# A change to a kernel

A Trainium2 kernel in Tile. Each change is traced through the code before it is run; then its result is given, and at the end why.

## The inputs

From the reference program:

~~~python
kernel_name = 'mk_xattn_ffn_d1_seqx_r4_ed9e60'
~~~

The reference program's inputs, by name, type and shape:

~~~text
x: float32 [2, 1024, 256]
ctx_1024: float32 [2, 154, 256]
L0_xattn_Wq: float32 [16, 256, 16]
L0_xattn_bq: float32 [16, 16]
L0_xattn_Wk: float32 [16, 256, 16]
L0_xattn_bk: float32 [16, 16]
L0_xattn_Wv: float32 [16, 256, 16]
L0_xattn_bv: float32 [16, 16]
L0_xattn_Wo: float32 [256, 256]
L0_xattn_bo: float32 [256]
L0_ffn_router_w: float32 [8, 256]
L0_ffn_w1: float32 [8, 1024, 256]
L0_ffn_w2: float32 [8, 256, 1024]
~~~

## The kernel

This version passes the check below.

~~~python
from contextlib import ExitStack
import concourse.bass as bass
import concourse.tile as tile
from concourse import mybir
from concourse._compat import with_exitstack
from concourse.masks import make_identity
F32 = mybir.dt.float32
AF = mybir.ActivationFunctionType
ALU = mybir.AluOpType
AX = mybir.AxisListType
PSUM = bass.MemoryType.PSUM
P = 128
B, S, D = 2, 1024, 256
H, DK = 16, 16
SC = 154
KC = SC // 2
E, FF, TOPK = 8, 1024, 2
EPS = 1e-5
NT = B * S // P
TB = 4
NB = NT // TB
DC = D // P
HC = FF // P
HPC = P // DK
NR = B * S
RPT = NR // P
LAST = E * RPT
NJ = TOPK * NR // P + E - 1
FULL = {n: TOPK * n * TB - E + 1 for n in (2, 3, 4)}
NOBODY = 1 << 20
I32 = mybir.dt.int32
QJ = 4
QG = H // QJ
QR = P // QJ
SM = P
SX = SC - P
@with_exitstack
def kernel_body(
    ctx: ExitStack,
    tc: tile.TileContext,
    x: bass.AP,
    cx: bass.AP,
    wq: bass.AP,
    wk: bass.AP,
    wv: bass.AP,
    wo: bass.AP,
    bq: bass.AP,
    bk: bass.AP,
    bv: bass.AP,
    bo: bass.AP,
    rw: bass.AP,
    w1: bass.AP,
    w2: bass.AP,
    out: bass.AP,
):
    nc = tc.nc
    const = ctx.enter_context(tc.tile_pool(name="const", bufs=1))
    work = ctx.enter_context(tc.tile_pool(name="work", bufs=2))
    ps = ctx.enter_context(tc.tile_pool(name="ps", bufs=2, space=PSUM))
    def ps_two(name):
        return ps.tile([P, 2, 512], F32, tag="two", name=name, bufs=2)
    def ps_one(shape, name):
        return ps.tile(shape, F32, tag="one", name=name, bufs=3)
    def ps_y(shape, name):
        return ps.tile(shape, F32, tag="y", name=name, bufs=1)
    def temp(shape, name):
        return work.tile(shape, F32, tag="et", name=name, bufs=4)
    cx_sb = temp([P, B, D], "cx_sb")
    cxr_sb = temp([SX, B, D], "cxr_sb")
    rows = cx.rearrange("(b s) d -> s b d", b=B)
    nc.sync.dma_start(out=cx_sb, in_=rows[0:SM])
    nc.sync.dma_start(out=cxr_sb, in_=rows[SM:SC])
    x_sb = []
    for n in range(NB):
        t = const.tile([P, TB, D], F32, name=f"x_sb{n}")
        x_sb.append(t)
    def load_x(n):
        rows = x[n * TB * P : (n + 1) * TB * P, :]
        nc.sync.dma_start(out=x_sb[n], in_=rows.rearrange("(i p) d -> p i d", p=P))
    def load(ap, shape, name):
        t = const.tile(shape, F32, name=name)
        nc.sync.dma_start(out=t, in_=ap)
        return t
    wk_sb = temp([P, DC, D], "wk_sb")
    nc.sync.dma_start(out=wk_sb, in_=wk)
    load_x(0)
    bkp = const.tile([P, QG], F32, name="bkp")
    bqp = const.tile([P, QG], F32, name="bqp")
    nc.vector.memset(bkp, 0.0)
    nc.vector.memset(bqp, 0.0)
    for src, dst in ((bk, bkp), (bq, bqp)):
        for j in range(QJ):
            for half in range(QG // DC):
                r = (half * QJ + j) * DK
                nc.sync.dma_start(
                    out=dst[j * QR : j * QR + DK, half : QG : QG // DC], in_=src[r : r + DK, :]
                )
    wv_sb = work.tile([P, DC, D], F32, tag="er", name="wv_sb", bufs=1)
    nc.sync.dma_start(out=wv_sb, in_=wv)
    wq_sb = temp([P, DC, D], "wq_sb")
    nc.sync.dma_start(out=wq_sb, in_=wq)
    bv_sb = load(bv.partition_broadcast(P), [P, D], "bv_sb")
    for n in range(1, NB):
        load_x(n)
    wop = const.tile([P, DC, D], F32, name="wop")
    for j in range(QJ):
        for gg in range(2):
            r = (gg * QJ + j) * DK
            nc.sync.dma_start(
                out=wop[j * QR + gg * DK : j * QR + (gg + 1) * DK, :, :], in_=wo[r : r + DK, :, :]
            )
    bo_sb = load(bo.partition_broadcast(P), [P, D], "bo_sb")
    rw_sb = load(rw, [P, DC, E], "rw_sb")
    ident = const.tile([P, P], F32, name="ident")
    make_identity(nc, ident)
    below = const.tile([P, P], F32, name="below")
    nc.gpsimd.memset(below, 1.0)
    nc.gpsimd.affine_select(
        out=below, in_=below, compare_op=ALU.is_gt, fill=0.0, base=0,
        pattern=[[1, P]], channel_multiplier=-1,
    )
    ones = const.tile([P, P], F32, name="ones")
    nc.gpsimd.memset(ones, 1.0)
    tok = const.tile([P, NT], I32, name="tok")
    nc.gpsimd.iota(tok, pattern=[[P, NT]], base=0, channel_multiplier=1)
    first = const.tile([P, E], F32, name="first")
    nc.gpsimd.iota(
        first, pattern=[[NR, E]], base=0, channel_multiplier=0,
        allow_small_or_imprecise_dtypes=True,
    )
    before = const.tile([P, E, E], F32, name="before")
    nc.gpsimd.memset(before, 1.0)
    nc.gpsimd.affine_select(
        out=before, in_=before, compare_op=ALU.is_gt, fill=0.0, base=0,
        pattern=[[1, E], [-1, E]], channel_multiplier=0,
    )
    upto = const.tile([P, E, E], F32, name="upto")
    nc.gpsimd.memset(upto, 1.0)
    nc.gpsimd.affine_select(
        out=upto, in_=upto, compare_op=ALU.is_ge, fill=0.0, base=0,
        pattern=[[1, E], [-1, E]], channel_multiplier=0,
    )
    many = const.tile([1, 2, RPT], F32, name="many")
    for k, base in enumerate((1, P)):
        nc.gpsimd.iota(
            many[:, k, :], pattern=[[P, RPT]], base=base, channel_multiplier=0,
            allow_small_or_imprecise_dtypes=True,
        )
    jth = const.tile([1, NJ], F32, name="jth")
    nc.gpsimd.iota(
        jth, pattern=[[1, NJ]], base=0, channel_multiplier=0,
        allow_small_or_imprecise_dtypes=True,
    )
    eps_sb = const.tile([P, 1], F32, name="eps_sb")
    nc.gpsimd.memset(eps_sb, EPS)
    dram = ctx.enter_context(tc.tile_pool(name="dram", bufs=1, space=bass.MemoryType.DRAM))
    x2n_d = dram.tile([NR, D], F32, name="x2n_d")
    tab_d = dram.tile([(LAST + 1) * P, 2], F32, name="tab_d")
    nobody = work.tile([P, LAST + 1, 2], F32, tag="hT", name="nobody")
    nc.gpsimd.memset(nobody, 0.0)
    nc.gpsimd.memset(nobody.bitcast(I32)[:, :, 0:1], NOBODY)
    nc.sync.dma_start(out=tab_d.rearrange("(p a) c -> p a c", p=P), in_=nobody)
    w2_sb = const.tile([P, E, HC * D], F32, name="w2_sb")
    def load_w2(e):
        nc.sync.dma_start(out=w2_sb[:, e, :], in_=w2[e].rearrange("p h d -> p (h d)"))
    def moments(mv, i, src):
        st = work.tile([P, nc.vector.BN_STATS_DIM], F32, tag="st", name="st", bufs=4)
        nc.vector.bn_stats(out=st, in_=src)
        nc.vector.bn_aggr(out=mv[:, i, :], in_=st)
    def inverse_deviation(mv, n, name):
        sd = work.tile([P, n], F32, tag=f"sd{name}", name=f"sd{name}")
        nc.scalar.activation(sd, mv[:, :, 1], AF.Sqrt, bias=eps_sb)
        r = work.tile([P, n], F32, tag=f"rs{name}", name=f"rs{name}")
        nc.vector.reciprocal(r, sd)
        return r
    def normalized(eng, src, mv, r, i):
        xn = work.tile([P, D], F32, tag="xn", name="xn", bufs=4)
        eng.tensor_scalar(
            xn, src, mv[:, i, 0:1], r[:, i : i + 1], ALU.subtract, ALU.mult
        )
        return xn
    mv1 = const.tile([P, NT, 2], F32, name="mv1")
    def first_norm(n):
        for i in range(TB):
            moments(mv1, n * TB + i, x_sb[n][:, i, :])
        return inverse_deviation(mv1[:, n * TB : (n + 1) * TB, :], TB, f"a{n}")
    wqp = const.tile([P, DC, QG, QJ, QR], F32, name="wqp")
    wkp = work.tile([P, DC, QG, QJ, QR], F32, tag="hT", name="wkp")
    for eng, src, dst in ((nc.vector, wk_sb, wkp), (nc.gpsimd, wq_sb, wqp)):
        eng.memset(dst, 0.0)
        for dc in range(DC):
            eng.tensor_copy(
                dst[:, dc, :, :, 0:DK],
                src[:, dc, :].rearrange("p (g j k) -> p g j k", g=QG, j=QJ),
            )
    mark = const.tile([P, 1], F32, name="mark")
    nc.vector.tensor_reduce(out=mark, in_=ident[:, DK::QR], axis=AX.X, op=ALU.add)
    nc.vector.tensor_scalar(bkp, bkp, mark, None, ALU.add)
    nc.vector.tensor_scalar(bqp, bqp, DK**-0.5, None, ALU.mult)
    cxT = work.tile([P, DC, B, SC], F32, tag="u", name="cxT", bufs=1)
    for dc in range(DC):
        tp = ps_one([P, B, SC], f"tpc{dc}")
        for b in range(B):
            cols = slice(dc * P, (dc + 1) * P)
            nc.tensor.transpose(tp[:, b, 0:SM], cx_sb[:, b, cols], ident)
            nc.tensor.transpose(tp[:, b, SM:SC], cxr_sb[:, b, cols], ident[:SX, :SX])
        nc.vector.tensor_copy(cxT[:, dc], tp)
    kaug = const.tile([P, B, QG, SC], F32, name="kaug")
    for g in range(QG):
        kp = ps_one([P, B, SC], f"kp{g}")
        for dc in range(DC):
            nc.tensor.matmul(
                kp, wkp[:, dc, g].rearrange("p j k -> p (j k)"), cxT[:, dc],
                start=dc == 0, stop=dc == DC - 1,
            )
        nc.scalar.activation(kaug[:, :, g, :], kp, AF.Identity, bias=bkp[:, g : g + 1])
    krem = const.tile([P, B, QG, QJ, QR], F32, name="krem")
    nc.gpsimd.memset(krem, 0.0)
    for j in range(QJ):
        r = slice(j * QR, (j + 1) * QR)
        for b in range(B):
            nc.gpsimd.tensor_copy(krem[r, b, :, j, 0:SX], kaug[r, b, :, SM:SC])
    vaug = const.tile([P, B, QG, QJ, QR], F32, name="vaug")
    nc.gpsimd.memset(vaug, 1.0)
    vrem = const.tile([P, B, QG, QJ, QR], F32, name="vrem")
    nc.gpsimd.memset(vrem, 0.0)
    cxrT = work.tile([P, DC, B, QJ, QR], F32, tag="w", name="cxrT", bufs=1)
    nc.gpsimd.memset(cxrT, 0.0)
    for b in range(B):
        for dc in range(DC):
            nc.vector.tensor_copy(
                cxrT[:, dc, b, :, 0:SX],
                cxT[:, dc, b, SM:SC].unsqueeze(1).to_broadcast([P, QJ, SX]),
            )
    bv_v = bv_sb.rearrange("p (g j k) -> p g j k", g=QG, j=QJ)
    for b in range(B):
        vp = ps_one([P, D], f"vp{b}")
        for dc in range(DC):
            nc.tensor.matmul(
                vp, cxT[:, dc, b, 0:SM], wv_sb[:, dc, :], start=dc == 0, stop=dc == DC - 1
            )
        nc.vector.tensor_tensor(
            vaug[:, b, :, :, 0:DK], vp.rearrange("p (g j k) -> p g j k", g=QG, j=QJ), bv_v,
            ALU.add,
        )
        vr = ps_one([P, D], f"vr{b}")
        for dc in range(DC):
            nc.tensor.matmul(
                vr, cxrT[:, dc, b].rearrange("p j k -> p (j k)"), wv_sb[:, dc, :],
                start=dc == 0, stop=dc == DC - 1,
            )
        vr_v = vr.rearrange("p (g j k) -> p g j k", g=QG, j=QJ)
        for j in range(QJ):
            r = slice(j * QR, j * QR + SX)
            nc.vector.tensor_tensor(
                vrem[r, b, :, j, 0:DK], vr_v[r, :, j, :], bv_v[r, :, j, :], ALU.add
            )
            nc.vector.memset(vrem[r, b, :, j, DK:QR], 1.0)
    rs1 = [first_norm(n) for n in range(NB)]
    state: dict = {}
    def prep_norm(n):
        state["xn", n] = [
            normalized(nc.gpsimd, x_sb[n][:, i, :], mv1[:, n * TB : (n + 1) * TB, :], rs1[n], i)
            for i in range(TB)
        ]
    def flip_half(n, key, to, dc):
        if dc == 0:
            state[to, n] = work.tile([P, DC, TB * P], F32, tag="xT", name=f"{to}{n}", bufs=1)
        dst = state[to, n]
        tp = ps_one([P, TB * P], f"{to}{n}_{dc}")
        for i, src in enumerate(state[key, n]):
            nc.tensor.transpose(
                tp[:, i * P : (i + 1) * P], src[:, dc * P : (dc + 1) * P], ident
            )
        if dc % 2:
            nc.scalar.copy(dst[:, dc, :], tp)
        else:
            nc.vector.tensor_copy(dst[:, dc, :], tp)
    negmax = const.tile([P, TB, QG, QJ, QR], F32, name="negmax")
    nc.gpsimd.memset(negmax, 0.0)
    def prep_q(n, g):
        if g == 0:
            state["q", n] = work.tile([P, QG, TB * P], F32, tag="q", name=f"q{n}")
        xnT = state["xnT", n]
        qp = ps_one([P, TB * P], f"qp{n}_{g}")
        for dc in range(DC):
            nc.tensor.matmul(
                qp, wqp[:, dc, g].rearrange("p j k -> p (j k)"), xnT[:, dc, :],
                start=dc == 0, stop=dc == DC - 1,
            )
        nc.scalar.activation(
            state["q", n][:, g, :], qp, AF.Identity, bias=bqp[:, g : g + 1], scale=DK**-0.5
        )
    def maxima(n, i, half):
        b, q = n * TB * P // S, state["q", n]
        g0 = half * 2
        sc = [ps_two(f"mx{n}_{i}_{half}_{pair}") for pair in range(2)]
        for gg in range(2):
            for j in range(QJ):
                r = slice(j * QR, j * QR + DK)
                nc.tensor.matmul(
                    sc[j // 2][:, j % 2, gg * SC : (gg + 1) * SC],
                    q[r, g0 + gg, i * P : (i + 1) * P], kaug[r, b, g0 + gg, :],
                    start=True, stop=True,
                )
        for pair in range(2):
            nc.vector.tensor_reduce(
                out=negmax[:, i, g0 : g0 + 2, pair * 2 : pair * 2 + 2, DK].rearrange(
                    "p g j -> p j g"
                ),
                in_=sc[pair][:, :, 0 : 2 * SC].rearrange("p j (g s) -> p j g s", g=2),
                axis=AX.X, op=ALU.max, negate=True,
            )
    def lower(n, g):
        q = state["q", n]
        tp = ps_one([P, TB * P], f"nm{n}_{g}")
        for i in range(TB):
            nc.tensor.transpose(
                tp[:, i * P : (i + 1) * P],
                negmax[:, i, g].rearrange("p j k -> p (j k)"), ident,
            )
        nc.vector.tensor_tensor(q[:, g, :], q[:, g, :], tp, ALU.add)
    def exps(n, g):
        b, q = n * TB * P // S, state["q", n]
        st = [ps_two(f"st{n}_{g}_{pair}") for pair in range(2)]
        for j in range(QJ):
            r = slice(j * QR, j * QR + DK + 1)
            nc.tensor.matmul(
                st[j // 2][:, j % 2, :], kaug[r, b, g, 0:SM], q[r, g, :], start=True, stop=True
            )
        for pair in range(2):
            et = temp([P, 2, TB * P], f"et{n}_{g}_{pair}")
            nc.scalar.activation(et, st[pair], AF.Exp)
            state["et", n, g, pair] = et
    def last_exps(n, half):
        b, q = n * TB * P // S, state["q", n]
        st = ps_two(f"sr{n}_{half}")
        for gg in range(2):
            g = half * 2 + gg
            nc.tensor.matmul(
                st[:, gg, :], krem[:, b, g].rearrange("p j k -> p (j k)"), q[:, g, :],
                start=True, stop=True,
            )
        et = work.tile([P, 2, TB * P], F32, tag="er", name=f"er{n}_{half}", bufs=1)
        nc.scalar.activation(et, st, AF.Exp)
        state["er", n, half] = et
    def values(n, g):
        b, half, gg = n * TB * P // S, g // 2, g % 2
        if g == 0:
            state["catT", n] = work.tile([P, DC, TB * P], F32, tag="catT", name=f"catT{n}", bufs=1)
        if gg == 0:
            state["u", n, half] = work.tile([P, 2, TB * P], F32, tag="u", name=f"u{n}_{half}", bufs=1)
        u = state["u", n, half]
        av = ps_one([P, TB * P], f"av{n}_{g}")
        nc.tensor.matmul(
            av, vrem[:, b, g].rearrange("p j k -> p (j k)"), state["er", n, half][:, gg, :],
            start=True, stop=False,
        )
        for j in range(QJ):
            nc.tensor.matmul(
                av[j * QR : (j + 1) * QR, :], vaug[:, b, g, j, :],
                state["et", n, g, j // 2][:, j % 2, :], start=False, stop=True,
            )
        nc.vector.transpose(u[:, gg, :], av)
        if gg:
            uv = u.rearrange("p g (b r) -> p b g r", r=QR)
            rd = work.tile([P, TB * P // QR, 2], F32, tag="rd", name=f"rd{n}_{half}")
            nc.vector.reciprocal(rd, uv[:, :, :, DK])
            w = work.tile([P, TB * P], F32, tag="w", name=f"w{n}_{half}", bufs=1)
            shape = [P, TB * P // QR, 2, DK]
            nc.vector.tensor_tensor(
                w.rearrange("p (b g k) -> p b g k", g=2, k=DK), uv[:, :, :, 0:DK],
                rd.unsqueeze(3).to_broadcast(shape), ALU.mult,
            )
            nc.vector.transpose(state["catT", n][:, half, :], w)
    mv2 = const.tile([P, NT, 2], F32, name="mv2")
    def add_bias(n):
        nc.gpsimd.tensor_tensor(
            x_sb[n], x_sb[n], bo_sb.unsqueeze(1).to_broadcast([P, TB, D]), ALU.add
        )
    def project(n, half):
        catT = state["catT", n]
        op = ps_one([P, 2, D], f"op{n}_{half}")
        for ii in range(2):
            i = half * 2 + ii
            for c in range(DC):
                nc.tensor.matmul(
                    op[:, ii, :], catT[:, c, i * P : (i + 1) * P], wop[:, c, :],
                    start=c == 0, stop=c == DC - 1,
                )
        two = slice(half * 2, half * 2 + 2)
        nc.vector.tensor_tensor(x_sb[n][:, two, :], op, x_sb[n][:, two, :], ALU.add)
        for i in (half * 2, half * 2 + 1):
            t = n * TB + i
            acc = x_sb[n][:, i, :]
            nc.sync.dma_start(out=out[t * P : (t + 1) * P, :], in_=acc)
            moments(mv2, t, acc)
            state["acc", t] = acc
    def second_norm(n):
        mv = mv2[:, n * TB : (n + 1) * TB, :]
        r = inverse_deviation(mv, TB, "b")
        state["x2n", n] = [
            normalized(nc.vector, state.pop(("acc", n * TB + i)), mv, r, i) for i in range(TB)
        ]
    def keep_rows(n):
        for i in range(TB):
            t = n * TB + i
            nc.sync.dma_start(out=x2n_d[t * P : (t + 1) * P, :], in_=state["x2n", n][i])
    seen = const.tile([P, E], F32, name="seen")
    nc.gpsimd.memset(seen, 0.0)
    def logits(n):
        x2T = state.pop(("x2T", n))
        lp = ps_one([P, TB, E], f"lp{n}")
        for i in range(TB):
            for dc in range(DC):
                nc.tensor.matmul(
                    lp[:, i, :], x2T[:, dc, i * P : (i + 1) * P], rw_sb[:, dc, :],
                    start=dc == 0, stop=dc == DC - 1,
                )
        shape = [P, TB, E]
        full = [P, TB, E, E]
        def small(s, name, dt=F32):
            return work.tile(s, dt, tag=name, name=f"{name}{n}", bufs=1)
        mx = small([P, TB], "mx")
        nc.vector.tensor_reduce(out=mx, in_=lp, axis=AX.X, op=ALU.max)
        pr = small(shape, "pr")
        nc.vector.tensor_tensor(pr, lp, mx.unsqueeze(2).to_broadcast(shape), ALU.subtract)
        nc.scalar.activation(pr, pr, AF.Exp)
        sm = small([P, TB], "sm")
        nc.vector.tensor_reduce(out=sm, in_=pr, axis=AX.X, op=ALU.add)
        nc.vector.reciprocal(sm, sm)
        nc.vector.tensor_tensor(pr, pr, sm.unsqueeze(2).to_broadcast(shape), ALU.mult)
        pj = pr.unsqueeze(2).to_broadcast(full)
        pe = pr.unsqueeze(3).to_broadcast(full)
        gt = work.tile(full, F32, tag="xn", name=f"gt{n}", bufs=4)
        nc.vector.tensor_tensor(gt, pj, pe, ALU.is_gt)
        eq = work.tile(full, F32, tag="xn", name=f"eq{n}", bufs=4)
        nc.vector.tensor_tensor(eq, pj, pe, ALU.is_equal)
        nc.vector.tensor_tensor(eq, eq, before.unsqueeze(1).to_broadcast(full), ALU.mult)
        nc.vector.tensor_tensor(gt, gt, eq, ALU.add)
        rank = small(shape, "rank")
        nc.vector.tensor_reduce(out=rank, in_=gt, axis=AX.X, op=ALU.add)
        took = small(shape, "took")
        nc.vector.tensor_scalar(took, rank, float(TOPK), None, ALU.is_lt)
        base = small(shape, "base")
        for i in range(TB):
            nc.vector.tensor_copy(base[:, i, :], seen)
            nc.vector.tensor_tensor(seen, seen, took[:, i, :], ALU.add)
        state["routed", n] = pr, rank, took, base
    def place(n):
        pr, rank, took, base = state.pop(("routed", n))
        shape = [P, TB, E]
        def small(s, name, dt=F32):
            return work.tile(s, dt, tag=name, name=f"{name}{n}", bufs=1)
        pp = ps_one([P, TB, E], f"pp{n}")
        nc.tensor.matmul(pp, below, took, start=True, stop=False)
        nc.tensor.matmul(pp, ones, base, start=False, stop=True)
        row = small(shape, "row")
        nc.vector.tensor_tensor(row, pp, first.unsqueeze(1).to_broadcast(shape), ALU.add)
        rows = small([P, TB, TOPK], "rows")
        entry = work.tile([P, TB, TOPK, 2], F32, tag="entry", name=f"entry{n}")
        for k in range(TOPK):
            one = small(shape, f"one{k}")
            nc.vector.tensor_scalar(one, rank, float(k), None, ALU.is_equal)
            pick = small(shape, f"pick{k}")
            nc.vector.tensor_tensor(pick, one, row, ALU.mult)
            nc.vector.tensor_reduce(out=rows[:, :, k], in_=pick, axis=AX.X, op=ALU.add)
            nc.vector.tensor_tensor(pick, one, pr, ALU.mult)
            nc.vector.tensor_reduce(out=entry[:, :, k, 1], in_=pick, axis=AX.X, op=ALU.add)
            nc.vector.tensor_copy(
                entry.bitcast(I32)[:, :, k, 0], tok[:, n * TB : (n + 1) * TB]
            )
        rows_i = work.tile([P, TB, TOPK], I32, tag="rows_i", name=f"rows_i{n}")
        nc.vector.tensor_copy(rows_i, rows)
        for i in range(TB):
            for k in range(TOPK):
                ins = nc.gpsimd.indirect_dma_start(
                    out=tab_d,
                    out_offset=bass.IndirectOffsetOnAxis(ap=rows_i[:, i, k : k + 1], axis=0),
                    in_=entry[:, i, k, :],
                    in_offset=None,
                )
                tc.declare_no_dep(ins.ins, group="table", reason="distinct rows")
                tc.add_to_no_dep_group("table", ins.ins)
    done = const.tile([1, E + 1], F32, name="done")
    nc.gpsimd.memset(done, 0.0)
    def plan(first_j, count, full):
        np_ = ps_one([P, E], f"np{first_j}")
        nc.tensor.matmul(np_, ones, seen, start=True, stop=True)
        def small(s, name, dt=F32):
            return work.tile(s, dt, tag=name, name=f"{name}{first_j}", bufs=1)
        num = small([1, E], "num")
        nc.vector.tensor_copy(num, np_[0:1, :])
        cmp = small([1, E, RPT], "cmp")
        nc.vector.tensor_tensor(
            cmp, num.unsqueeze(2).to_broadcast([1, E, RPT]),
            many[:, int(full)].unsqueeze(1).to_broadcast([1, E, RPT]), ALU.is_ge,
        )
        til = small([1, E], "til")
        nc.vector.tensor_reduce(out=til, in_=cmp, axis=AX.X, op=ALU.add)
        nc.vector.tensor_tensor(til, til, done[:, 0:E], ALU.subtract)
        part = small([1, E, E], "part")
        nc.vector.tensor_tensor(
            part, til.unsqueeze(1).to_broadcast([1, E, E]), upto[0:1], ALU.mult
        )
        end = small([1, E], "end")
        nc.vector.tensor_reduce(out=end, in_=part, axis=AX.X, op=ALU.add)
        over = work.tile([1, NJ, E], F32, tag="over", name=f"over{first_j}", bufs=1)[:, 0:count, :]
        nc.vector.tensor_tensor(
            over, jth[:, 0:count].unsqueeze(2).to_broadcast([1, count, E]),
            end.unsqueeze(1).to_broadcast([1, count, E]), ALU.is_ge,
        )
        which = const.tile([1, 2, count], F32, name=f"which{first_j}")
        nc.vector.tensor_reduce(out=which[:, 0, :], in_=over, axis=AX.X, op=ALU.add)
        nc.vector.tensor_scalar(which[:, 0, :], which[:, 0, :], float(E - 1), None, ALU.min)
        skip = small([1, E], "skip")
        nc.vector.tensor_scalar(skip, til, -1.0, float(RPT), ALU.mult, ALU.add)
        nc.vector.tensor_tensor(skip, skip, done[:, 0:E], ALU.subtract)
        nc.vector.tensor_tensor(skip, skip, done[:, 1 : E + 1], ALU.add)
        nc.vector.tensor_tensor(
            over, over, skip.unsqueeze(1).to_broadcast([1, count, E]), ALU.mult
        )
        nc.vector.tensor_reduce(out=which[:, 1, :], in_=over, axis=AX.X, op=ALU.add)
        nc.vector.scalar_tensor_tensor(
            out=which[:, 1, :], in0=jth[:, 0:count], scalar=done[:, 0:1], in1=which[:, 1, :],
            op0=ALU.add, op1=ALU.add,
        )
        nc.vector.tensor_scalar(which[:, 1, :], which[:, 1, :], float(LAST), None, ALU.min)
        which_i = const.tile([1, 2, count], I32, name=f"which_i{first_j}")
        nc.vector.tensor_copy(which_i, which)
        for k in range(count):
            state["which", first_j + k] = which_i[:, :, k : k + 1]
        if full:
            nc.vector.tensor_tensor(end, end, til, ALU.subtract)
            nc.vector.tensor_scalar(end, end, -1.0, float(count), ALU.mult, ALU.add)
            nc.vector.tensor_scalar(end, end, 0.0, None, ALU.max)
            nc.vector.tensor_tensor(end, end, til, ALU.min)
            nc.vector.tensor_tensor(done[:, 0:E], done[:, 0:E], end, ALU.add)
    SP, PE = mybir.EngineType.SP, mybir.EngineType.PE
    xg = [const.tile([P, D], F32, name=f"xg{i}") for i in range(3)]
    ag = [const.tile([P, D], F32, name=f"ag{i}") for i in range(3)]
    for t in xg + ag:
        nc.gpsimd.memset(t, 0.0)
    ents = const.tile([P, NJ, 2], F32, name="ents")
    def chosen(j, row, engine, most):
        return nc.values_load(
            state["which", j][0:1, row, :], engines=[engine], min_val=0, max_val=most,
            skip_runtime_bounds_check_because="clamped by plan()",
        )
    def entries(j):
        tile_ = chosen(j, 1, SP, LAST)
        nc.sync.dma_start(out=ents[:, j, :], in_=tab_d[bass.ds(tile_ * P, P), :])
    def row_of(j):
        return bass.IndirectOffsetOnAxis(ap=ents.bitcast(I32)[:, j, 0:1], axis=0)
    def reach(j):
        return next((n * TB * P for n, count in sorted(FULL.items()) if j < count), NR)
    def fetch_weights(j):
        e = chosen(j, 0, SP, E - 1)
        w1t = work.tile([P, DC, FF], F32, tag="w1", name=f"w1_{j}")
        nc.sync.dma_start(out=w1t, in_=w1[bass.ds(e, 1)].rearrange("e p c f -> p (e c) f"))
        state["w1", j] = w1t
    def fetch_rows(j):
        nc.gpsimd.indirect_dma_start(
            out=xg[j % 3], out_offset=None, in_=x2n_d[0 : reach(j), :], in_offset=row_of(j),
            bounds_check=reach(j) - 1, oob_is_err=False,
        )
    def flip_rows(j):
        xgT = work.tile([P, DC, P], F32, tag="xgT", name=f"xgT{j}")
        tp = ps_one([P, DC, P], f"xgt{j}")
        for dc in range(DC):
            nc.tensor.transpose(tp[:, dc, :], xg[j % 3][:, dc * P : (dc + 1) * P], ident)
        nc.vector.tensor_copy(xgT, tp)
        state["xgT", j] = xgT
    def expand(j, half):
        if half == 0:
            state["hT", j] = work.tile([P, HC, P], F32, tag="hT", name=f"hT{j}")
        w1t, xgT, hT = state["w1", j], state["xgT", j], state["hT", j]
        hp = ps_one([P, HC // 2, P], f"hp{j}_{half}")
        for q in range(HC // 2):
            hc = half * (HC // 2) + q
            for dc in range(DC):
                nc.tensor.matmul(
                    hp[:, q, :], w1t[:, dc, hc * P : (hc + 1) * P], xgT[:, dc, :],
                    start=dc == 0, stop=dc == DC - 1,
                )
        nc.scalar.activation(hT[:, half * (HC // 2) : (half + 1) * (HC // 2), :], hp, AF.Gelu)
    def gather_sum(j):
        if j < FULL[NB]:
            return
        nc.gpsimd.indirect_dma_start(
            out=ag[j % 3], out_offset=None, in_=out[0 : reach(j), :], in_offset=row_of(j),
            bounds_check=reach(j) - 1, oob_is_err=False,
        )
    def contract(j, half):
        hT = state["hT", j]
        if half == 0:
            state["e", j] = chosen(j, 0, PE, E - 1)
            state["yp", j] = ps_y([P, D], f"yp{j}")
        e, yp = state["e", j], state["yp", j]
        flat = w2_sb.rearrange("p e f -> p (e f)")
        for hc in range(half * (HC // 2), (half + 1) * (HC // 2)):
            nc.tensor.matmul(
                yp, hT[:, hc, :], flat[:, bass.ds(e * (HC * D) + hc * D, D)],
                start=hc == 0, stop=hc == HC - 1,
            )
        if half == 0:
            return
        if j < FULL[NB]:
            nc.vector.tensor_scalar(ag[j % 3], yp, ents[:, j, 1:2], None, ALU.mult)
            nc.gpsimd.indirect_dma_start(
                out=out[0 : reach(j), :], in_=ag[j % 3], in_offset=None, out_offset=row_of(j),
                bounds_check=reach(j) - 1, compute_op=ALU.add,
            )
            return
        nc.vector.scalar_tensor_tensor(
            out=ag[j % 3], in0=yp, scalar=ents[:, j, 1:2], in1=ag[j % 3],
            op0=ALU.mult, op1=ALU.add,
        )
        nc.gpsimd.indirect_dma_start(
            out=out[0 : reach(j), :], in_=ag[j % 3], in_offset=None, out_offset=row_of(j),
            bounds_check=reach(j) - 1, oob_is_err=False,
        )
    def run(steps):
        for what, *args in steps:
            what(*args)
    def flips(n, key, to):
        return [(flip_half, n, key, to, dc) for dc in range(DC)]
    def middle(n):
        p, m = n - 1, n + 1
        old, new, newer = n > 0, m < NB, m + 1 < NB
        q = [(prep_q, m, g) for g in range(QG)] if new and n else [None] * QG
        mx = [(maxima, m, i, half) for i in range(TB) for half in range(2)] if new else [None] * 8
        x2 = flips(p, "x2n", "x2T") if old else [None] * DC
        xt = flips(m + 1, "xn", "xnT") if newer else [None] * DC
        steps = [
            (exps, n, 0), old and (values, p, QG - 1), (last_exps, n, 0), q[0],
            old and (project, p, 0), (exps, n, 1), old and (project, p, 1), q[1],
            old and (second_norm, p), q[2], mx[0], q[3], (values, n, 0), mx[1],
            old and (keep_rows, p), x2[0], (load_w2, n * 2), (exps, n, 2), x2[1], mx[2],
            old and (logits, p), newer and (prep_norm, m + 1), mx[3], (values, n, 1),
            (last_exps, n, 1), (add_bias, n), mx[4], old and (place, p), xt[0], mx[5], xt[1],
        ]
        if p in (1, 2):
            j0 = FULL.get(p, 0)
            steps += tiles_from(j0, FULL[p + 1] - j0)
        steps += [
            (load_w2, n * 2 + 1), mx[6], (exps, n, 3), mx[7], (values, n, 2),
        ] + ([(lower, m, g) for g in range(QG)] if new else [])
        return [step for step in steps if step]
    def tiles_from(j0, count):
        first = [(fetch_weights, 0), (entries, 0), (fetch_weights, 1)] if j0 == 0 else []
        rest = [(entries, j) for j in range(j0 + (j0 == 0), j0 + count)]
        return [(plan, j0, count, True)] + first + rest
    def last():
        n = NB - 1
        return [
            (values, n, QG - 1), (project, n, 0), (project, n, 1), (second_norm, n), (keep_rows, n),
        ] + flips(n, "x2n", "x2T") + [(logits, n), (place, n)]
    def experts(j0, j1, listed=()):
        def fetch(k):
            if k >= j1:
                return []
            early = [(fetch_weights, k)] if ("w1", k) not in state else []
            return early + ([] if k in listed else [(entries, k)]) + [(fetch_rows, k)]
        for j in range(j0, j1):
            first, final = j == j0, j == j1 - 1
            if first:
                yield fetch(j) + fetch(j + 1) + [(flip_rows, j)]
            yield fetch(j + 2) + [(expand, j, 0)]
            yield ([] if final else [(flip_rows, j + 1)]) + [(expand, j, 1)]
            if first:
                yield [(gather_sum, j)]
            else:
                yield [(contract, j - 1, 0)]
                yield [(contract, j - 1, 1), (gather_sum, j)]
        yield [(contract, j1 - 1, 0), (contract, j1 - 1, 1)]
    def both(steps, parts, every):
        k = 0.0
        for step in steps:
            run([step])
            k += every
            while k >= 1:
                k -= 1
                run(next(parts, []))
    with tc.manual_schedule(engines={mybir.EngineType.PE}):
        run([(prep_norm, 0)] + flips(0, "xn", "xnT") + [(prep_q, 0, g) for g in range(QG)])
        run([(prep_norm, 1), (maxima, 0, 0, 0)])
        also = flips(1, "xn", "xnT") + [(prep_q, 1, g) for g in range(QG)]
        for k in range(1, TB * 2):
            run(also[k - 1 : k] + [(maxima, 0, k // 2, k % 2)])
        run([(lower, 0, g) for g in range(QG)])
        for n in range(2):
            run(middle(n))
        n1, n2, n3 = FULL[2], FULL[3], FULL[4]
        parts = experts(0, NJ, range(n2))
        steps = middle(2)
        known = max(k for k, step in enumerate(steps) if step[0] is entries) + 1
        run(steps[:known])
        both(steps[known:], parts, 1.2)
        both(middle(3), parts, 0.8)
        both(last(), parts, 2.0)
        plan(n2, n3 - n2, True)
        for _ in range(4):
            run(next(parts))
        plan(n3, NJ - n3, False)
        for part in parts:
            run(part)
def _rows(np, a):
    return a.reshape(-1, P, a.shape[-1]).transpose(1, 0, 2)
def _laid_out(np, x, ctx_1024, Wq, bq, Wk, bk, Wv, bv, Wo, bo, router_w, w1, w2):
    def heads(w):
        return _rows(np, w.transpose(1, 0, 2).reshape(D, H * DK))
    return {
        "x": x.reshape(B * S, D),
        "cx": ctx_1024.reshape(B * SC, D),
        "wq": heads(Wq),
        "wk": heads(Wk),
        "wv": heads(Wv),
        "wo": _rows(np, Wo),
        "bq": bq.reshape(DC, P).T,
        "bk": bk.reshape(DC, P).T,
        "bv": bv.reshape(1, D),
        "bo": bo.reshape(1, D),
        "rw": _rows(np, router_w.T),
        "w1": w1.reshape(E, FF, DC, P).transpose(0, 3, 2, 1),
        "w2": w2.reshape(E, D, HC, P).transpose(0, 3, 2, 1),
    }
_INS = [
    "x", "ctx_1024", "L0_xattn_Wq", "L0_xattn_bq", "L0_xattn_Wk", "L0_xattn_bk",
    "L0_xattn_Wv", "L0_xattn_bv", "L0_xattn_Wo", "L0_xattn_bo", "L0_ffn_router_w",
    "L0_ffn_w1", "L0_ffn_w2",
]
_ORDER = ["x", "cx", "wq", "wk", "wv", "wo", "bq", "bk", "bv", "bo", "rw", "w1", "w2"]
def kernel(**inputs):
    import numpy as _np
    import concourse.bacc as _bacc
    import concourse.tile as _tile
    from concourse import mybir as _mybir
    from concourse.bass_utils import run_bass_kernel_spmd as _run
    nc = _bacc.Bacc("TRN2", target_bir_lowering=False, num_devices=1)
    laid = _laid_out(_np, *[_np.asarray(inputs[name]) for name in _INS])
    arrays, args = {}, []
    for name in _ORDER:
        a = _np.ascontiguousarray(laid[name])
        arrays[f"in_{name}_dram"] = a
        args.append(nc.dram_tensor(f"in_{name}_dram", a.shape, _mybir.dt.from_np(a.dtype), kind="ExternalInput").ap())
    args.append(nc.dram_tensor("out_0_dram", (B * S, D), _mybir.dt.float32, kind="ExternalOutput").ap())
    with _tile.TileContext(nc) as tc:
        kernel_body(tc, *args)
    r = _run(nc, [arrays], core_ids=[0])
    return r.results[0]["out_0_dram"].reshape(B, S, D)
~~~

## The check

Each version is built for the chip and then run in the instruction-level simulator with its race detector on. The run must end, and the outputs must be finite and agree with the reference within bounds. A version can fail by a data race, a semaphore race, a deadlock, NaN or inf, wrong values, a read of memory that it has not written, or a refusal by the build. The simulator fills memory that was never written with NaN and refuses most reads of bytes that still belong to an earlier tile. Tile gives a tile its slot at its first write; tiles of one tag take their slots in the order in which the code first writes them, while other ready work may be reordered; a deadlock over slots is found when the kernel is built.

## Change 1, to the kernel above

~~~diff
--- before.py
+++ after.py
@@ -27,6 +27,7 @@
 LAST = E * RPT
 NJ = TOPK * NR // P + E - 1
 FULL = {n: TOPK * n * TB - E + 1 for n in (2, 3, 4)}
+FREE = FULL[2]
 NOBODY = 1 << 20
 I32 = mybir.dt.int32
 QJ = 4
@@ -167,9 +168,11 @@
         st = work.tile([P, nc.vector.BN_STATS_DIM], F32, tag="st", name="st", bufs=4)
         nc.vector.bn_stats(out=st, in_=src)
         nc.vector.bn_aggr(out=mv[:, i, :], in_=st)
-    def inverse_deviation(mv, n, name):
+    def deviation(mv, n, name):
         sd = work.tile([P, n], F32, tag=f"sd{name}", name=f"sd{name}")
         nc.scalar.activation(sd, mv[:, :, 1], AF.Sqrt, bias=eps_sb)
+        return sd
+    def inverse(sd, n, name):
         r = work.tile([P, n], F32, tag=f"rs{name}", name=f"rs{name}")
         nc.vector.reciprocal(r, sd)
         return r
@@ -183,7 +186,7 @@
     def first_norm(n):
         for i in range(TB):
             moments(mv1, n * TB + i, x_sb[n][:, i, :])
-        return inverse_deviation(mv1[:, n * TB : (n + 1) * TB, :], TB, f"a{n}")
+        return inverse(deviation(mv1[:, n * TB : (n + 1) * TB, :], TB, f"a{n}"), TB, f"a{n}")
     wqp = const.tile([P, DC, QG, QJ, QR], F32, name="wqp")
     wkp = work.tile([P, DC, QG, QJ, QR], F32, tag="hT", name="wkp")
     for eng, src, dst in ((nc.vector, wk_sb, wkp), (nc.gpsimd, wq_sb, wqp)):
@@ -297,7 +300,7 @@
         sc = [ps_two(f"mx{n}_{i}_{half}_{pair}") for pair in range(2)]
         for gg in range(2):
             for j in range(QJ):
-                r = slice(j * QR, j * QR + DK)
+                r = slice(j * QR, (j + 1) * QR)
                 nc.tensor.matmul(
                     sc[j // 2][:, j % 2, gg * SC : (gg + 1) * SC],
                     q[r, g0 + gg, i * P : (i + 1) * P], kaug[r, b, g0 + gg, :],
@@ -324,7 +327,7 @@
         b, q = n * TB * P // S, state["q", n]
         st = [ps_two(f"st{n}_{g}_{pair}") for pair in range(2)]
         for j in range(QJ):
-            r = slice(j * QR, j * QR + DK + 1)
+            r = slice(j * QR, (j + 1) * QR)
             nc.tensor.matmul(
                 st[j // 2][:, j % 2, :], kaug[r, b, g, 0:SM], q[r, g, :], start=True, stop=True
             )
@@ -396,9 +399,11 @@
             nc.sync.dma_start(out=out[t * P : (t + 1) * P, :], in_=acc)
             moments(mv2, t, acc)
             state["acc", t] = acc
+    def second_root(n):
+        state["sd", n] = deviation(mv2[:, n * TB : (n + 1) * TB, :], TB, "b")
     def second_norm(n):
         mv = mv2[:, n * TB : (n + 1) * TB, :]
-        r = inverse_deviation(mv, TB, "b")
+        r = inverse(state["sd", n], TB, "b")
         state["x2n", n] = [
             normalized(nc.vector, state.pop(("acc", n * TB + i)), mv, r, i) for i in range(TB)
         ]
@@ -418,7 +423,6 @@
                     start=dc == 0, stop=dc == DC - 1,
                 )
         shape = [P, TB, E]
-        full = [P, TB, E, E]
         def small(s, name, dt=F32):
             return work.tile(s, dt, tag=name, name=f"{name}{n}", bufs=1)
         mx = small([P, TB], "mx")
@@ -426,15 +430,22 @@
         pr = small(shape, "pr")
         nc.vector.tensor_tensor(pr, lp, mx.unsqueeze(2).to_broadcast(shape), ALU.subtract)
         nc.scalar.activation(pr, pr, AF.Exp)
+        state["pr", n] = pr
+    def choose(n):
+        pr = state["pr", n]
+        shape = [P, TB, E]
+        full = [P, TB, E, E]
+        def small(s, name, dt=F32):
+            return work.tile(s, dt, tag=name, name=f"{name}{n}", bufs=1)
         sm = small([P, TB], "sm")
         nc.vector.tensor_reduce(out=sm, in_=pr, axis=AX.X, op=ALU.add)
         nc.vector.reciprocal(sm, sm)
         nc.vector.tensor_tensor(pr, pr, sm.unsqueeze(2).to_broadcast(shape), ALU.mult)
         pj = pr.unsqueeze(2).to_broadcast(full)
         pe = pr.unsqueeze(3).to_broadcast(full)
-        gt = work.tile(full, F32, tag="xn", name=f"gt{n}", bufs=4)
+        pair = work.tile([P, 2, TB, E, E], F32, tag="w", name=f"gt{n}", bufs=1)
+        gt, eq = pair[:, 0], pair[:, 1]
         nc.vector.tensor_tensor(gt, pj, pe, ALU.is_gt)
-        eq = work.tile(full, F32, tag="xn", name=f"eq{n}", bufs=4)
         nc.vector.tensor_tensor(eq, pj, pe, ALU.is_equal)
         nc.vector.tensor_tensor(eq, eq, before.unsqueeze(1).to_broadcast(full), ALU.mult)
         nc.vector.tensor_tensor(gt, gt, eq, ALU.add)
@@ -556,7 +567,8 @@
         return next((n * TB * P for n, count in sorted(FULL.items()) if j < count), NR)
     def fetch_weights(j):
         e = chosen(j, 0, SP, E - 1)
-        w1t = work.tile([P, DC, FF], F32, tag="w1", name=f"w1_{j}")
+        tag = "q" if j >= FREE and (j - FREE) % 4 < 2 else "w1"
+        w1t = work.tile([P, DC, FF], F32, tag=tag, name=f"w1_{j}")
         nc.sync.dma_start(out=w1t, in_=w1[bass.ds(e, 1)].rearrange("e p c f -> p (e c) f"))
         state["w1", j] = w1t
     def fetch_rows(j):
@@ -635,76 +647,74 @@
         steps = [
             (exps, n, 0), old and (values, p, QG - 1), (last_exps, n, 0), q[0],
             old and (project, p, 0), (exps, n, 1), old and (project, p, 1), q[1],
-            old and (second_norm, p), q[2], mx[0], q[3], (values, n, 0), mx[1],
-            old and (keep_rows, p), x2[0], (load_w2, n * 2), (exps, n, 2), x2[1], mx[2],
-            old and (logits, p), newer and (prep_norm, m + 1), mx[3], (values, n, 1),
-            (last_exps, n, 1), (add_bias, n), mx[4], old and (place, p), xt[0], mx[5], xt[1],
+            old and (second_root, p), q[2], mx[0], q[3], old and (second_norm, p),
+            old and (keep_rows, p), (values, n, 0), mx[1], x2[0], (load_w2, n * 2),
+            (exps, n, 2), x2[1], mx[2], old and (logits, p), newer and (prep_norm, m + 1), mx[3],
+            (values, n, 1), (last_exps, n, 1), old and (choose, p), (add_bias, n), mx[4], xt[0],
+            old and (place, p), mx[5], xt[1],
         ]
-        if p in (1, 2):
-            j0 = FULL.get(p, 0)
-            steps += tiles_from(j0, FULL[p + 1] - j0)
+        if p == 1:
+            steps += tiles_from(0, FULL[2])
         steps += [
             (load_w2, n * 2 + 1), mx[6], (exps, n, 3), mx[7], (values, n, 2),
         ] + ([(lower, m, g) for g in range(QG)] if new else [])
         return [step for step in steps if step]
     def tiles_from(j0, count):
-        first = [(fetch_weights, 0), (entries, 0), (fetch_weights, 1)] if j0 == 0 else []
-        rest = [(entries, j) for j in range(j0 + (j0 == 0), j0 + count)]
-        return [(plan, j0, count, True)] + first + rest
-    def last():
-        n = NB - 1
-        return [
-            (values, n, QG - 1), (project, n, 0), (project, n, 1), (second_norm, n), (keep_rows, n),
-        ] + flips(n, "x2n", "x2T") + [(logits, n), (place, n)]
-    def experts(j0, j1, listed=()):
-        def fetch(k):
-            if k >= j1:
-                return []
-            early = [(fetch_weights, k)] if ("w1", k) not in state else []
-            return early + ([] if k in listed else [(entries, k)]) + [(fetch_rows, k)]
-        for j in range(j0, j1):
-            first, final = j == j0, j == j1 - 1
-            if first:
-                yield fetch(j) + fetch(j + 1) + [(flip_rows, j)]
-            yield fetch(j + 2) + [(expand, j, 0)]
-            yield ([] if final else [(flip_rows, j + 1)]) + [(expand, j, 1)]
-            if first:
-                yield [(gather_sum, j)]
-            else:
-                yield [(contract, j - 1, 0)]
-                yield [(contract, j - 1, 1), (gather_sum, j)]
-        yield [(contract, j1 - 1, 0), (contract, j1 - 1, 1)]
+        early = [(fetch_weights, 0), (fetch_weights, 1)] if j0 == 0 else []
+        return [(plan, j0, count, True)] + early + [(entries, j) for j in range(j0, j0 + count)]
+    def experts():
+        def ahead(j):
+            weights = min(j + (2 if j + 2 < FREE else 3), NJ - 1)
+            got = [(fetch_weights, k) for k in range(j, weights + 1) if ("w1", k) not in state]
+            return got + [(fetch_rows, k) for k in range(j + 2, min(j + 3, NJ))]
+        yield [(fetch_rows, 0), (fetch_rows, 1), (flip_rows, 0)]
+        for j in range(NJ):
+            yield ahead(j) + [(expand, j, 0), (expand, j, 1)]
+            flip = [(flip_rows, j + 1)] if j + 1 < NJ else []
+            yield flip + ([(contract, j - 1, 0)] if j else [])
+            yield ([(contract, j - 1, 1)] if j else []) + [(gather_sum, j)]
+        yield [(contract, NJ - 1, 0), (contract, NJ - 1, 1)]
     def both(steps, parts, every):
         k = 0.0
         for step in steps:
             run([step])
-            k += every
+            k += every if step[0] in products else 0
             while k >= 1:
                 k -= 1
                 run(next(parts, []))
-    with tc.manual_schedule(engines={mybir.EngineType.PE}):
+    products = (exps, last_exps, values, project, flip_half, logits, place)
+    SP_, PE_ = mybir.EngineType.SP, mybir.EngineType.PE
+    ordered = {SP_, PE_, mybir.EngineType.DVE, mybir.EngineType.Activation}
+    with tc.manual_schedule(engines=ordered):
         run([(prep_norm, 0)] + flips(0, "xn", "xnT") + [(prep_q, 0, g) for g in range(QG)])
         run([(prep_norm, 1), (maxima, 0, 0, 0)])
         also = flips(1, "xn", "xnT") + [(prep_q, 1, g) for g in range(QG)]
         for k in range(1, TB * 2):
             run(also[k - 1 : k] + [(maxima, 0, k // 2, k % 2)])
         run([(lower, 0, g) for g in range(QG)])
-        for n in range(2):
+        for n in range(NB - 1):
             run(middle(n))
         n1, n2, n3 = FULL[2], FULL[3], FULL[4]
-        parts = experts(0, NJ, range(n2))
-        steps = middle(2)
-        known = max(k for k, step in enumerate(steps) if step[0] is entries) + 1
-        run(steps[:known])
-        both(steps[known:], parts, 1.2)
-        both(middle(3), parts, 0.8)
-        both(last(), parts, 2.0)
-        plan(n2, n3 - n2, True)
-        for _ in range(4):
+        parts = experts()
+        steps = middle(NB - 1)
+        run(steps[:4])
+        both(steps[4:], parts, 1.0)
+        run(tiles_from(n1, n2 - n1))
+        n = NB - 1
+        both(
+            [(values, n, QG - 1), (project, n, 0), (project, n, 1), (second_root, n),
+             (second_norm, n), (keep_rows, n)] + flips(n, "x2n", "x2T")
+            + [(logits, n), (choose, n), (place, n)],
+            parts, 2.0,
+        )
+        run([(plan, n2, n3 - n2, True)])
+        for _ in range(3):
             run(next(parts))
-        plan(n3, NJ - n3, False)
+        run([(plan, n3, NJ - n3, False)] + [(entries, j) for j in range(n2, n2 + 4)])
+        later = iter(range(n2 + 4, NJ))
         for part in parts:
             run(part)
+            run([(entries, j) for _, j in zip(range(1), later)])
 def _rows(np, a):
     return a.reshape(-1, P, a.shape[-1]).transpose(1, 0, 2)
 def _laid_out(np, x, ctx_1024, Wq, bq, Wk, bk, Wv, bv, Wo, bo, router_w, w1, w2):
~~~

### Trace

1. Hunks in order.
 - `FREE = FULL[2]` is 9.
 - `inverse_deviation` splits into `deviation` (ACT, tag `sd…`) and `inverse` (DVE, tag `rs…`); `first_norm` calls both.
 - `maxima` and `exps` contract 32 rows instead of 16 and 17 (PSUM tag `two`).
 - `second_root` is split from `second_norm`.
 - `logits` is split into `logits` and `choose`; `gt`/`eq` move from tag `xn` to one tile on tag `w`.
 - `fetch_weights` sends some tiles to tag `q`.
 - `middle` is reordered; only p == 1 plans there.
 - `tiles_from`, `experts` and `both` are rewritten; `last` goes.
 - SP, DVE and ACT join PE in manual order; the tail is re-sequenced.

2. 32-row contraction: are rows 16..31 of `q` and `kaug` finite and harmless? `eng.memset(dst, 0.0)` covers all of `wkp` and `wqp`, and only `0:DK` is copied in, so the products there are 0. `bqp` and `bkp` are memset whole. `mark` sums `ident[:, DK::QR]`, giving 1 at partitions 16, 48, 80 and 112. So `kaug` row 16 is 1 and rows 17..31 are 0, while all of `q` rows 16..31 are 0 before `lower`. In `maxima` row 16 adds 0·1. `lower(m, g)` stands after `mx[7]`, so no maximum sees a lowered row. After `lower`, row 16 holds the negated maximum; rows 17..31 add transposed `negmax` zeros from its memset. Scores are unchanged.

3. Do different row tiles meet in one bank? Row group j writes `sc[j // 2][:, j % 2]`: [P, 2, 512] fp32 is two 2 KiB banks, so each j has its own bank. Both `gg` writes of one j share a row tile and take columns 0..153 and 154..307. Row starts 0, 32, 64, 96 are the tile positions the Trainium skill's TensorE page allows. No collision.

4. Norm split: `second_root(p)` writes `state["sd", p]` after both `project` calls made the moments; `second_norm` reads it later, in the tail too. The name and bytes exist.

5. `choose`: `logits` stores `pr` after its Exp; `choose` redefines `shape`, `full` and `small`. The pair tile is 2·4·8·8·4 = 2048 bytes, equal to `w` (512·4) and `cxrT`. Its halves are both written before `gt` and `eq` are read. On tag `w`, bufs 1, order is w(n,0) in `values(n, 1)`, pair(p), w(n,1) in `values(n, 3)`; each one's readers precede the next in code. `pr`, `rank`, `took` and `base` are used by `place(p)` before the next `logits`. Closed.

6. Tag `xn`, bufs 4: in `middle(1)` and `middle(2)`, `second_norm(p)` takes the slots of the tiles from `prep_norm(n+1)`, flipped at the end of the previous `middle`. `prep_norm(m+1)` comes after `keep_rows(p)` and both x2 flips. Tag `xT`, bufs 1: `q[3]` precedes `x2[0]`, and `logits` precedes `xt[0]`. Both clear.

7. Tags `w1` and `q`: a `q` tile is 4·512·4 = 8192 bytes, and so is a weight tile, 2·1024·4. Weights 9, 10, 13, 14, … use `q`; 0..8, 11, 12, 15, 16, … use `w1`. `ahead(7)` gets 9 and 10, displacing q2 and q3. The last reader of q3 is `exps(3, 3)` in `middle(3)`.

8. Where does `ahead(7)` fall? Part indices are 0, then 1+3j for `ahead(j)`. After `steps[:4]` of `middle(3)` the counted steps are exps, project, values, flip, exps, flip, logits, values, last_exps, place, exps, values: 12, so parts 0..11. The tail list counts 7 at rate 2: parts 12..25. `ahead(7)` is part 22, after `exps(3, 3)`. `ahead(8)` gets 11, in the slot of 7; `ahead(9)` gets 12, in the slot of 8; `ahead(10)` gets 13, in the slot of 9. At `ahead(35)` weight 38 is fetched and later ones add none. Each displaced expansion is earlier in code.

9. For j < 7 two `w1` slots are asked for two ahead: `ahead(0)` emits fetch 2 before `expand(0, ·)`. Does ordered SP lock? SP stalls until both `expand(0)` halves finish. Between them stand only `fetch_rows(2)`, on the Pool queue, the Gelus on ACT, and the PE matmuls, whose inputs (w1_0, xgT0) come from earlier SP work. No instruction of `expand(0)` needs a later SP one. The same shape holds to j = 6. No cycle.

10. Other tags under full ordering: `et` (4 slots): `exps(n, 1)` displaces the pair of group (p,3), read by the earlier `values(p, 3)`. `er` (1): `values(p, 3)` precedes `last_exps(n, 0)`. `catT`: `project(p, 1)` precedes `values(n, 0)`. `hT` (2): `expand(j)` displaces hT of j−2, read by `contract(j-2, 1)` in round j−1. `y`: `contract(j-1, 1)` precedes `contract(j, 0)`. All backward.

11. Indices: `plan(0)` gives 0..8 with entries in `middle(2)`; `tiles_from(9, 8)` runs after `place(2)` and before `choose(3)` alters `seen`, so only blocks 0..2 count, matching `FULL[3]` = 17. Parts 26..28 reach `ahead(9)`: weight 12, rows 11; known. Plans for 17..24 and 25..38 come after `place(3)`, with entries 17..20, then one per part from part 29. `fetch_rows(21)` is at part 58; entries 21 follow part 29, and entries 38 follow part 46. No late read.

12. DRAM: `fetch_rows(9)`, reach 1536, follows `keep_rows(2)`; contracts 9..16 follow `project(2)`; 17 and up follow `project(3)`. `gather_sum(j)` for j ≥ 25 still stands after `contract(j-1, 1)`. Buffer `xg[(j+2)%3]` was last read by `flip_rows(j-1)`, earlier.

13. `contract` reads `w2_sb` at a runtime expert. `load_w2(7)` comes after `place`, so parts 0..9 precede it, holding `contract(0)` and `contract(1)`. Could either want expert 7? Blocks 0 and 1 give 2048 choices, at most 1024 to expert 7, so experts 0..6 hold at least 1024. Remainders take at most 7·127 = 889, leaving 135, hence at least two full tiles before expert 7. Tiles 0 and 1 are never expert 7. `contract(2, 0)` is part 11, after the load. `load_w2(6)` precedes part 4, before any contract.

14. Forecast: no failing place was found. The riskiest new access is the weight fetch into `q`, closed by the part count that puts `ahead(7)` after `exps(3, 3)`; next is the ordered SP queue, closed by step 9. How manual order treats slot waits is not printed, which leaves some doubt.

Verdict before the run: it passes the check (chance of passing: 83 in 100).

### Result

The version passed the check.

## Why change 1 passed

A near version deadlocked:

~~~text
DeadlockException: Deadlock detected!
Tile gt0_973 (needed by I-974, InstTensorTensor from kernel.py::447) is waiting for a slot of tag 'xn' of pool 'work' (bufs=4); all of that tag's slots are held by xn_932, xn_934, xn_936, xn_938.
If the tiles on a line above must be live at the same time, raise bufs= for their tag or give some of them another tag.
  line 758, in kernel: with _tile.TileContext(nc) as tc:
~~~

From that version to this one:

~~~diff
--- before.py
+++ after.py
@@ -444,7 +444,7 @@
         pj = pr.unsqueeze(2).to_broadcast(full)
         pe = pr.unsqueeze(3).to_broadcast(full)
-        gt = work.tile(full, F32, tag="xn", name=f"gt{n}", bufs=4)
+        pair = work.tile([P, 2, TB, E, E], F32, tag="w", name=f"gt{n}", bufs=1)
+        gt, eq = pair[:, 0], pair[:, 1]
         nc.vector.tensor_tensor(gt, pj, pe, ALU.is_gt)
-        eq = work.tile(full, F32, tag="xn", name=f"eq{n}", bufs=4)
         nc.vector.tensor_tensor(eq, pj, pe, ALU.is_equal)
         nc.vector.tensor_tensor(eq, eq, before.unsqueeze(1).to_broadcast(full), ALU.mult)
@@ -715,5 +715,5 @@
         for part in parts:
             run(part)
-            run([(entries, j) for j, _ in zip(later, range(1))])
+            run([(entries, j) for _, j in zip(range(1), later)])
 def _rows(np, a):
     return a.reshape(-1, P, a.shape[-1]).transpose(1, 0, 2)
~~~

The place most easily broken is `choose`. It runs after `(prep_norm, m + 1)`, which fills all four `xn` slots, and before `xt[0]` and `xt[1]`, whose transposes are the last readers of those tiles.

The near version still had `gt = work.tile(full, F32, tag="xn", name=f"gt{n}", bufs=4)` there. Its message names `gt0_973`, wanted by I-974, with the slots held by `xn_932, xn_934, xn_936, xn_938`. By the code these are likely the tiles of `prep_norm(3)` in `middle(1)`.

DVE follows written order, so the compare holds back the reductions of `mx[4]`. They would free both `two` slots that `mx[5]` needs. On ordered PE, `xt[1]` stands behind `mx[5]`, and both stand behind the matmuls of `place(p)`, which read the `took` that the same `choose` has yet to write, so the `xn` tiles are never released. The waiting tile and its holders are in the message; the rest of the cycle is read from the code.

`pair = work.tile([P, 2, TB, E, E], F32, tag="w", name=f"gt{n}", bufs=1)` keeps it right. The `w` tiles before and after it are written and read on DVE alone, and each one's readers precede the next first write. In the passing kernel before the change, `logits` held these writes and stood before `prep_norm(m + 1)`, after the x2 flips.

On a chip. No chip run of this version is shown, and a pass in the simulator leaves that open.

The trace in hindsight. The forecast was right. Steps 5 and 6 decided it: step 5 follows `pair` through tag `w`, and step 6 follows `xn` through the norms and flips. Neither shows the cycle that `xn` would have made.
Step 9 is false in "whose inputs (w1_0, xgT0) come from earlier SP work". `xgT` comes from a Pool gather in `fetch_rows`, PE transposes and a DVE `tensor_copy` in `flip_rows`. All stand earlier in the code, so its finding holds.
Recounted and true: 12 and 7 counted steps, `ahead(7)` at part 22, 2048 bytes for `pair`, 135 and two full tiles.
Step 14's doubt about manual order and slots is settled for the build by the pass. No step rests on left-out lines.

To carry over. When a step is moved between a producer that fills every slot of a tag and that producer's last readers, list each tile the step takes from the tag and check, under the ordered queues, whether those readers can still run before it.
